# A change to a kernel

A Trainium2 kernel in raw Bass. Each change is traced through the code before it is run; then its result is given, and at the end why.

## The inputs

From the reference program:

~~~python
kernel_name = 'mk_metaformer_d1_conv_nhwc512_7bcb44'
~~~

The reference program's inputs, by name, type and shape:

~~~text
x: float32 [64, 14, 14, 512]
L0_conv_Wu: float32 [512, 1024]
L0_conv_bu: float32 [1024]
L0_conv_Wv: float32 [512, 1024]
L0_conv_bv: float32 [1024]
L0_conv_Wo: float32 [1024, 512]
L0_conv_bo: float32 [512]
L0_conv_rpe_pos_w: float32 [2, 512]
L0_conv_rpe_pos_b: float32 [512]
L0_conv_rpe_w1: float32 [512, 512]
L0_conv_rpe_b1: float32 [512]
L0_conv_rpe_w2: float32 [512, 512]
L0_conv_rpe_b2: float32 [512]
L0_conv_rpe_w3: float32 [512, 512]
L0_conv_rpe_b3: float32 [512]
L0_conv_rpe_out_w: float32 [512, 1024]
L0_conv_rpe_out_b: float32 [1024]
L0_ffn_fc1_w: float32 [2048, 512]
L0_ffn_fc1_b: float32 [2048]
L0_ffn_fc2_w: float32 [256, 2048]
L0_ffn_fc2_b: float32 [256]
~~~

## The kernel

This version passes the check below. Parts that the changes do not touch are left out, as marked.

~~~python
from contextlib import ExitStack
import numpy as np
import concourse.bass as bass
from concourse import mybir
F32 = mybir.dt.float32
F32R = mybir.dt.float32r
U32 = mybir.dt.uint32
ALU = mybir.AluOpType
ACT = mybir.ActivationFunctionType
P = 128
IMAGES, SIDE = 64, 14
POS = SIDE * SIDE
HALF = POS // 2
ROWS_HALF = SIDE // 2
TOKENS = IMAGES * POS
TILES = TOKENS // P
E = 512
EC = E // P
D = 1024
DC = D // P
HID = 2048
HC = HID // P
LL = E // 2
LC = LL // P
REL = 2 * SIDE - 1
NREL = REL * REL
W_REL = -(-NREL // 4) * 4
OT = -(-NREL // P)
CC = 16
# ... lines 30 to 36 stand in the diff
LN1_EPS, LN2_EPS, RMS_EPS = 1e-6, 1e-5, 1e-6
class Env:
    pass
def rel_mlp(nc, d, env):
    L = 4
    HW = W_REL // 2
    PIECE = 2048
    W1_BANKS = LC * HID // 512
    with ExitStack() as ctx:
        sb = lambda n, s, t=F32: ctx.enter_context(nc.sbuf_tensor(n, s, t))
        sem = lambda n: ctx.enter_context(nc.semaphore(n))
        pos = sb("pos", [3, W_REL])
        pos_w = sb("pos_w", [3, E])
        bias = sb("mlp_bias", [1, L - 1, E])
        gamma = sb("gamma", [P, OT])
        bout = sb("bout", [P, D])
        w = [[sb(f"mlp_w{p}{i}", [P, EC, E], F32R) for p in ("hi", "lo")] for i in range(2)]
        wout = env.wv
        H = [[sb(f"mlp_h{p}{i}", [P, EC, OT * P], F32R) for p in ("hi", "lo")] for i in range(2)]
        relu_sq = sb("mlp_relu_sq", [P, 2, 2, W_REL])
        relu, sq = relu_sq[:, 0], relu_sq[:, 1]
        T = sb("mlp_T", [P, OT * P])
        R = sb("mlp_R", [1, W_REL])
        ones = sb("ones", [P, 1])
        crms, cinv, coef = sb("mlp_crms", [P, OT]), sb("mlp_cinv", [P, OT]), sb("mlp_coef", [P, OT])
        interp = sb("interp", [P, EC, LL])
        fc1 = [relu_sq.rearrange("p a b n -> p (a b n)")[:, 0:HID], env.fc1_place]
        banks = [ctx.enter_context(nc.psum_tensor(f"mlp_ps{i}", [P, 512], F32)) for i in range(8)]
# ... lines 65 to 73 left out
        wv_staged, wv_hi = sem("wv_staged"), sem("wv_hi_done")
        rows = lambda name: d[name].rearrange("(k p) n -> p k n", p=P)
        pieces = [(rows(f"L0_conv_rpe_w{i + 1}"), w[i % 2][0][:], w[i % 2][1][:]) for i in range(L - 1)]
        for i in range(2):
            k = slice(i * EC // 2, (i + 1) * EC // 2)
            pieces.append((rows("L0_conv_rpe_out_w")[:, k, :], wout[0][:, k, :], wout[1][:, k, :]))
        staged = [sem(f"mlp_staged{i}") for i in range(len(pieces))]
        stage = [env.shared[:, i * PIECE:(i + 1) * PIECE].rearrange("p (k n) -> p k n", k=src.shape[1])
                 for i, (src, _, _) in enumerate(pieces)]
        SPLIT_AT = {(0, 1): 0, (1, 1): 1, (2, 0): 2, (2, 1): 3, (2, 3): 4}
        fed = interpolation().reshape(EC, P, LC, P).any(axis=(1, 3))
        last_fed = [max(k for k in range(EC) if fed[k, r]) for r in range(LC)]
        block = ctx.enter_context(nc.Block())
        half = lambda t, n: t[..., n * HW:(n + 1) * HW]
        @block.sync
        def _(sp):
            sp.dma_start(pos[:], d["rel_pos"]).then_inc(pos_loaded, 16)
            sp.dma_start(pos_w[0:2, :], d["L0_conv_rpe_pos_w"]).then_inc(pos_loaded, 16)
            sp.dma_start(pos_w[2:3, :], d["L0_conv_rpe_pos_b"].unsqueeze(0)).then_inc(pos_loaded, 16)
            for i in range(len(pieces)):
                sp.dma_start(stage[i], pieces[i][0]).then_inc(staged[i], 16)
                if i < L - 1:
                    sp.dma_start(bias[:, i, :], d[f"L0_conv_rpe_b{i + 1}"].unsqueeze(0)).then_inc(bias_loaded, 16)
            sp.dma_start(gamma[:], d["rel_gamma"]).then_inc(small_loaded, 16)
            b = d["L0_conv_rpe_out_b"]
            sp.dma_start(bout[:], bass.AP(b.tensor, 0, [[0, P], [1, D]])).then_inc(small_loaded, 16)
# ... lines 100 to 103 left out
            for i in range(2):
                sp.dma_start(env.xA[i][:], d["x"][i * P:(i + 1) * P, :]).then_inc(env.xA_loaded[i], 16)
# ... lines 106 to 108 left out
            for t in range(OT):
                sp.wait_ge(a_ready, 2 * (t + 1))
                n = min(P, NREL - t * P)
                dst = bass.AP(env.a_dram.tensor, t * P * CC, [[CC, n], [NREL * CC, CHUNKS], [1, CC]])
                sp.dma_start(dst, env.a_tile[0:n, t, :].rearrange("p (k c) -> p k c", c=CC)).then_inc(env.a_stored, 16)
# ... lines 114 to 116 left out
            for i in range(W1_BANKS):
                sp.wait_ge(w1_out[i % 2], i // 2 + 1)
                r, n = i // (HID // 512), i % (HID // 512)
                sp.dma_start(env.w1_dram[r * P:(r + 1) * P, n * 512:(n + 1) * 512], env.w1_tile[:, i, :]).then_inc(env.w1_stored, 16)
        @block.tensor
        def _(pe):
            def three(out, a, b, first, last):
                for i, (p, q) in enumerate(((0, 0), (0, 1), (1, 0))):
                    mm = nc.tensor.matmul(out, a[p], b[q], start=(first and i == 0), stop=(last and i == 2))
                return mm
            pe.wait_ge(pos_loaded, 48)
            for l in range(L):
                if l:
                    pe.wait_ge(w_lo, l)
                for m in range(EC):
                    use = EC * l + m
                    c = slice(m * P, (m + 1) * P)
# ... lines 134 to 137 left out
                    for n in range(2):
                        if l == 0:
                            nc.tensor.matmul(out[n], pos_w[:, c], half(pos, n), start=True, stop=True).then_inc(prod, 1)
                            continue
                        for k in range(EC):
                            if m == 0 and n == 0:
                                pe.wait_ge(lo_ready, EC * (l - 1) + k + 1)
                            three(out[n], [t[:, k, c] for t in w[(l - 1) % 2]], [half(t[:, k, 0:W_REL], n) for t in H[(l - 1) % 2]],
                                  k == 0, False)
                        if m == 0 and n == 0:
# ... lines 148 to 150 left out
                            for i in range(2):
                                if l > 1:
                                    pe.wait_ge(rooted, 2 * (l - 2) + i + 1)
                                nc.tensor.matmul(banks[6 + i][0:1, 0:HW], ones[:], half(T[:, 0:W_REL], i),
                                                 start=True, stop=True).then_inc(summed, 1)
                    if l:
# ... lines 157 to 159 left out
                        for n in range(2):
                            nc.tensor.matmul(out[n], bias[:, l - 1, c], half(R, n), start=False, stop=True).then_inc(prod, 1)
# ... lines 162 to 182 left out
            pe.wait_ge(a_ready, 2 * OT)
            pe.wait_ge(col_rooted, 1)
            for k in range(EC):
                pe.wait_ge(fc1_loaded[k % 2], 16 * (k // 2 + 1))
                for r in range(LC):
                    if fed[k, r]:
                        for n in range(HID // 512):
                            mm = nc.tensor.matmul(banks[HID // 512 * r + n][:], interp[:, k, r * P:(r + 1) * P], fc1[k % 2][:, n * 512:(n + 1) * 512],
# ... lines 191 to 196 left out
        def _(act):
            for l in range(L):
                if l:
                    for n in range(2):
# ... lines 201 to 203 left out
                        nc.scalar.activation(half(R, n), banks[6 + n][0:1, 0:HW], ACT.Sqrt, scale=1.0 / E).then_inc(rooted, 1)
                for m in range(EC):
# ... lines 206 to 210 left out
                    for dst in (relu[:, use % 2], H[l % 2][0][:, m]):
                        for n in range(2):
                            ins = nc.scalar.activation(half(dst, n), bank[n], ACT.Relu)
# ... lines 214 to 216 left out
                    for n in range(2):
                        ins = nc.scalar.activation(half(sq[:, use % 2], n), bank[n], ACT.Square)
                    ins.then_inc(squared, 1)
                    if (l, m) in SPLIT_AT:
                        i = SPLIT_AT[l, m]
                        act.wait_ge(staged[i], 16)
                        if i == 2:
                            act.wait_ge(prod, 2 * EC * 2)
                        nc.scalar.copy(pieces[i][1], stage[i]).then_inc(w_hi, 1)
            act.wait_ge(small_loaded, 48)
            act.wait_ge(w_lo, len(pieces))
            for t in range(OT):
                if t == 2:
                    act.wait_ge(col_summed, 1)
                    nc.scalar.activation(crms[:], banks[6][:, 0:OT], ACT.Sqrt, scale=1.0 / E).then_inc(col_rooted, 1)
                nc.scalar.activation(env.a_tile[:, t, :], bout[:], ACT.Copy, scale=gamma[:, t:t + 1]).then_inc(gb_ready, 1)
            act.wait_ge(wv_staged, 32)
            act.wait_ge(a_prod, 2 * OT)
            nc.scalar.copy(env.wv[0][:], env.wv_stage).then_inc(wv_hi, 1)
            for i in range(1, W1_BANKS, 2):
                act.wait_ge(w1_prod, i + 1)
                nc.scalar.copy(env.w1_tile[:, i, :], banks[i][:]).then_inc(w1_out[1], 1)
        @block.gpsimd
        def _(pool):
            for n, i in enumerate(SPLIT_AT.values()):
                pool.wait_ge(w_hi, n + 1)
                nc.gpsimd.tensor_tensor(pieces[i][2], stage[i], pieces[i][1].bitcast(F32), ALU.subtract).then_inc(w_lo, 1)
        @block.vector
        def _(dve):
            nc.vector.memset(ones[:], 1.0).then_inc(ones_set, 1)
            nc.vector.memset(T[:], E / P).then_inc(T_set, 1)
# ... lines 248 to 250 left out
            for l in range(L):
                for m in range(EC):
                    use = EC * l + m
                    dve.wait_ge(relu_ready, 2 * (use + 1))
                    nc.vector.tensor_tensor(H[l % 2][1][:, m, 0:W_REL], relu[:, use % 2], H[l % 2][0][:, m, 0:W_REL].bitcast(F32),
                                            ALU.subtract).then_inc(lo_ready, 1)
# ... lines 257 to 259 left out
                    elif m:
                        dve.wait_ge(added, use)
                    nc.vector.scalar_tensor_tensor(out=T[:, 0:W_REL], in0=T[:, 0:W_REL], scalar=RMS_EPS if m == 0 else 1.0,
# ... lines 263 to 269 left out
            for t in range(OT):
# ... lines 271 to 276 left out
            dve.wait_ge(wv_hi, 1)
            nc.vector.tensor_tensor(env.wv[1][:], env.wv_stage, env.wv[0][:].bitcast(F32), ALU.subtract)
# ... lines 279 to 281 left out
def values(nc, d, env):
    with ExitStack() as ctx:
        sb = lambda n, s, t=F32: ctx.enter_context(nc.sbuf_tensor(n, s, t))
        sem = lambda n: ctx.enter_context(nc.semaphore(n))
        (wvh, wvl), ident = env.wv, env.ident
        bvb = sb("bvb", [P, D])
        minus_half = sb("minus_halfA", [P, 1])
        step_in = sb("step_inA", [P, 1])
        x, x_loaded = env.xA, env.xA_loaded
        xn = [sb(f"xnA{i}", [P, E]) for i in range(2)]
        xth = [sb(f"xthA{i}", [P, E], F32R) for i in range(2)]
        xtl = [sb(f"xtlA{i}", [P, E], F32R) for i in range(2)]
        v = [sb(f"vA{i}", [P, D]) for i in range(2)]
        stat = [sb(f"statA{i}", [P, 6]) for i in range(2)]
        mv = [sb(f"mvA{i}", [P, 2]) for i in range(2)]
        var = [sb(f"varA{i}", [P, 1]) for i in range(2)]
        rstd = [sb(f"rstdA{i}", [P, 1]) for i in range(2)]
# ... lines 299 to 304 stand in the diff
        v_prod, v_pre, v_act = sem("v_prod"), sem("v_pre"), sem("v_act")
        block = ctx.enter_context(nc.Block())
        PAIRS = TILES // 2
        def first_pair(step):
            for s in range(2):
                step(0, s, True)
        def more_pairs(eng, step, lo, hi):
            with eng.Fori(lo, hi) as j:
                for s in range(2):
                    step(j, s, False)
        @block.sync
        def _(sp):
            def load(j, s, first):
# ... lines 318 to 333 stand in the diff
                    sp.wait_ge(env.a_stored, 16 * OT)
                    sp.wait_ge(env.w1_stored, 16 * LC * HID // 512)
# ... lines 336 to 341 stand in the diff
            pool.wait_ge(const_set, 1)
            def root(j, s, first):
                pool.wait_ge(var_ready, 2 * j + s + 1)
                if not first:
# ... lines 346 to 352 stand in the diff
                t = 2 * j + s
                dve.wait_ge(x_loaded[s], 16 * (j + 1) if not first else 16)
                nc.vector.bn_stats(stat[s][:], x[s][:]).then_inc(chain, 1)
                dve.wait_ge(chain, t + 1)
                nc.vector.memset(step_in[:], 0.0)
# ... lines 358 to 361 left out
                if not first:
                    dve.wait_ge(turned, t - 1)
                nc.vector.tensor_scalar(xn[s][:], x[s][:], mv[s][:, 0:1], rstd[s][:], ALU.subtract, ALU.mult).then_inc(normed, 1)
            def low(j, s, first):
                t = 2 * j + s
                dve.wait_ge(hi_ready, t + 1)
                if not first:
                    dve.wait_ge(v_prod, t - 1)
                nc.vector.tensor_tensor(xtl[s][:], psT[s][:], xth[s][:].bitcast(F32), ALU.subtract).then_inc(lo_ready, 1)
            def bias(j, s, first):
                t = 2 * j + s
                dve.wait_ge(v_prod, t + 1)
                if not first:
                    dve.wait_ge(v_stored[s], 16 * j)
                for n in range(2):
                    c = slice(n * 512, (n + 1) * 512)
# ... lines 378 to 389 left out
            with dve.Fori(1, PAIRS - 1) as j:
# ... lines 391 to 394 left out
            for s in range(2):
                bias(PAIRS - 1, s, False)
        @block.tensor
        def _(pe):
            def turn(j, s, first):
                t = 2 * j + s
                pe.wait_ge(normed, t + 1)
                if not first:
# ... lines 403 to 406 left out
            def project(j, s, first):
                t = 2 * j + s
                pe.wait_ge(lo_ready, t + 1)
                if not first:
                    pe.wait_ge(v_pre, 2 * (t - 1))
                parts = [(xth[s], wvh), (xth[s], wvl), (xtl[s], wvh)]
                for n in range(2):
                    for k in range(EC):
                        for i, (a, b) in enumerate(parts):
# ... lines 416 to 424 left out
            with pe.Fori(1, PAIRS - 1) as j:
# ... lines 426 to 428 left out
            for s in range(2):
                project(PAIRS - 1, s, False)
        @block.scalar
        def _(act):
            def high(j, s, first):
                t = 2 * j + s
                act.wait_ge(turned, t + 1)
                if not first:
                    act.wait_ge(v_prod, t - 1)
                nc.scalar.copy(xth[s][:], psT[s][:]).then_inc(hi_ready, 1)
            def silu(j, s, first):
# ... lines 440 to 443 left out
                act.dma_start(env.v_dram[bass.ds(t * P, P), :], v[s][:]).then_inc(v_stored[s], 16)
            high(0, 0, True)
            high(0, 1, True)
            with act.Fori(1, PAIRS) as j:
                for s in range(2):
                    high(j, s, False)
                    silu(j - 1, s, False)
            for s in range(2):
# ... lines 452 to 462 stand in the diff
        sp.dma_start(env.T[par][p * SIDE:(p + 1) * SIDE].rearrange("q (r s) c -> q r (s c)", r=TROWS),
                     src.rearrange("o q r f -> (o q) r f")).then_inc(env.T_loaded[par], 16)
def token_pairs(rows, g, nt):
    return rows[bass.ds(g * GT * P, nt * P), :].rearrange("(t p e) c -> p t (e c)", p=P, e=2)
def in_pairs(t, nt):
    return t[:, 0:nt, :].rearrange("p (t e) c -> p t (e c)", e=2)
def convolve(nc, d, env):
    VCH = D // VC
    TPV = VC // CC
    HQ = CC // 2
    BANKS = HQ // 2
    with ExitStack() as ctx:
        sb = lambda n, s, t=F32: ctx.enter_context(nc.sbuf_tensor(n, s, t))
# ... lines 476 to 485 stand in the diff
        @block.sync
        def _(sp):
            def store_y(n, par):
                for h in range(2):
                    dst = env.y_dram.rearrange("(n h q) (b p) -> n h b q p", h=2, q=HQ, p=POS)[bass.ds(n, 1), h]
                    sp.dma_start(dst.rearrange("o b q p -> (o b) q p"), y[par][h * IMAGES:(h + 1) * IMAGES]).then_inc(y_stored[par], 16)
            def chunk(j, s, tt, first, last):
                n = 2 * TPV * j + TPV * s + tt
                if not (first and n < 2):
                    sp.wait_ge(bank_ready, BANKS * (n - 1))
                    load_T(sp, nc, env, n, tt % 2)
                if 2 <= tt < 2 + V_PIECES:
                    if s == 0:
                        load_v(sp, nc, env, j, 1, tt - 2)
                    elif not last:
                        load_v(sp, nc, env, j + 1, 0, tt - 2)
                if not (first and n < 2):
# ... lines 503 to 518 stand in the diff
                        chunk(j, s, tt, False, False)
            for s in range(2):
                for tt in range(TPV):
                    chunk(VCH // 2 - 1, s, tt, False, True)
            for n in (CHUNKS - 2, CHUNKS - 1):
# ... lines 524 to 529 left out
        def _(pe):
            def chunk(j, s, tt, first):
                n = 2 * TPV * j + TPV * s + tt
                par = tt % 2
                if tt == 0:
                    pe.wait_ge(v_loaded[s], 2 * V_PIECES * 16 * (j + 1))
                pe.wait_ge(T_loaded[par], ROWS_HALF * 16 * (TPV * j + TPV // 2 * s + tt // 2 + 1))
                for h in range(2):
                    for qq in range(BANKS):
                        bank = ps[par * BANKS + qq]
                        if h == 0 and not (first and n < 2):
                            pe.wait_ge(out_dve if qq % 2 == 0 else out_act, BANKS // 2 * (n - 2) + qq // 2 + 1)
                        for q in (2 * qq, 2 * qq + 1):
                            for kh in range(2):
                                c = h * HQ + q
                                mm = nc.tensor.matmul(bank[h * IMAGES:(h + 1) * IMAGES, (q % 2) * POS:(q % 2 + 1) * POS],
                                                      v[s][:, kh, :, tt * CC + c],
                                                      T[par][:, kh * HALF:kh * HALF + POS, c],
                                                      start=(kh == 0), stop=(kh == 1))
                        if h == 1:
                            mm.then_inc(bank_ready, 1)
            for s in range(2):
                for tt in range(TPV):
                    chunk(0, s, tt, True)
            with pe.Fori(1, VCH // 2) as j:
                for s in range(2):
                    for tt in range(TPV):
                        chunk(j, s, tt, False)
        def evacuate(eng, copy, done, odd):
            def chunk(j, s, tt, first):
                n = 2 * TPV * j + TPV * s + tt
                par = tt % 2
                if not (first and n < 2):
                    eng.wait_ge(y_stored[par], 32 * (TPV * j + TPV // 2 * s + tt // 2))
                for qq in range(odd, BANKS, 2):
                    eng.wait_ge(bank_ready, BANKS * n + qq + 1)
                    copy(y[par][:, 2 * qq:2 * qq + 2, ::-1],
                         ps[par * BANKS + qq][:, 0:2 * POS].rearrange("p (q n) -> p q n", q=2)).then_inc(done, 1)
            for s in range(2):
                for tt in range(TPV):
                    chunk(0, s, tt, True)
            with eng.Fori(1, VCH // 2) as j:
                for s in range(2):
                    for tt in range(TPV):
# ... lines 574 to 589 stand in the diff
    GP = G // 2
    YR, HR = 4, 3
    with ExitStack() as ctx:
        sb = lambda n, s, t=F32: ctx.enter_context(nc.sbuf_tensor(n, s, t))
        psum = lambda n: ctx.enter_context(nc.psum_tensor(n, [P, 512], F32))
        sem = lambda n: ctx.enter_context(nc.semaphore(n))
        ident, x, x_loaded = env.ident, env.x, env.x_loaded
        bu, b1 = sb("bu", [P, DC]), sb("b1", [P, HC])
        bo, b2 = sb("bo", [P, E]), sb("b2", [P, LL])
        minus_half = sb("minus_half", [P, GT])
        step_in, half_col, warm = sb("step_in", [P, 1]), sb("half_col", [P, 1]), sb("warm", [P, 2])
        xn, x1, r = (sb(n, [P, GT, E]) for n in ("xn", "x1", "r"))
# ... lines 602 to 606 left out
        llh, lll = sb("llh", [P, LC, GP], F32R), sb("lll", [P, LC, GP], F32R)
# ... lines 608 to 621 left out
        xn_ready, turned, xth_ready, xtl_ready, bo_added = (sem(n) for n in ("xn_ready", "turned", "xth_ready", "xtl_ready", "bo_added"))
# ... lines 623 to 629 left out
        staged = [sem(f"w_staged{i}") for i in range(2)]
        w_hi, w_lo = sem("w_hi"), sem("w_lo")
        block = ctx.enter_context(nc.Block())
# ... lines 633 to 636 left out
        for src, (hi, lo) in ((d["L0_conv_Wo"], env.wo), (env.w1_dram, env.w1), (d["fc2_wT"], env.w2)):
            src = src.rearrange("(k p) n -> p k n", p=P)
            for i in range(2):
                k = slice(i * src.shape[1] // 2, (i + 1) * src.shape[1] // 2)
                pieces.append((src[:, k, :], hi[:, k, :], lo[:, k, :]))
        WO = 2
        def stage(i):
# ... lines 644 to 655 left out
        def _(sp):
            def load_constants():
                for t, name in ((bu, "bu"), (b1, "b1")):
                    sp.dma_start(t[:], d[name]).then_inc(const_loaded, 16)
                for t, name, n in ((bo, "L0_conv_bo", E), (b2, "L0_ffn_fc2_b", LL)):
                    sp.dma_start(t[:], bass.AP(d[name].tensor, 0, [[0, P], [1, n]])).then_inc(const_loaded, 16)
            def load_x(g, nt):
                sp.dma_start(in_pairs(x, nt), token_pairs(x_rows, g, nt)).then_inc(x_loaded, 16)
            def load_y(g, m, nt):
                sp.dma_start(y[:, m % YR, 0:nt * P], env.y_dram[m * P:(m + 1) * P, bass.ds(g * G, nt * P)]).then_inc(y_loaded[m % YR], 16)
            for i, (src, _, _) in enumerate(pieces):
                if i == WO:
# ... lines 668 to 672 left out
                sp.dma_start(stage(i), src).then_inc(staged[i % 2], 16)
            def step(g, cur, prev, last, nxt, age):
                if last:
                    sp.wait_ge(out_ready, GT // 2 * (g - 2) + last // 2)
                    sp.dma_start(token_pairs(out_rows, g - 2, last), in_pairs(r, last)).then_inc(out_stored, 16)
                if cur:
                    for m in range(YR, DC):
                        sp.wait_ge(z_made, DC * g + m - YR + 1)
                        load_y(g, m, cur)
                if nxt:
                    for m in range(YR):
                        sp.wait_ge(z_made, DC * g + m + YR + 1)
                        load_y(g + 1, m, nxt)
                    sp.wait_ge(bo_added, GT * g + cur)
                    load_x(g + 1, nxt)
            iterations(sp, step)
            sp.wait_ge(out_stored, 16 * GROUPS)
        @block.gpsimd
        def _(pool):
            nc.gpsimd.memset(minus_half[:], -0.5).then_inc(half_set, 1)
            pool.wait_ge(half_set, 1)
            def first_norm(g, nt):
                pool.wait_ge(var1_ready, g + 1)
# ... lines 696 to 698 left out
            def step(g, cur, prev, last, nxt, age):
# ... lines 700 to 702 left out
                for i in range(GT):
                    if i % 2 and i < prev:
                        pool.wait_ge(s_ready, GT * (g - 1) + i + 1)
                        if age >= 2:
                            pool.wait_ge(rest_ready, g - 1)
                        nc.gpsimd.tensor_tensor(s4[:, i // 2, :], s[:, i - 1, :], s[:, i, :], ALU.add).then_inc(s4_ready, 1)
                    if i < cur:
                        if i == 0:
                            pool.wait_ge(xn_ready, GT * g + cur)
                            if age == 0:
# ... lines 713 to 715 left out
                        nc.gpsimd.tensor_tensor(x1[:, i, :], x[:, i, :], bo[:], ALU.add).then_inc(bo_added, 1)
                if nxt:
                    first_norm(g + 1, nxt)
            iterations(pool, step)
        @block.tensor
        def _(pe):
            def turn(g, i, age):
                pe.wait_ge(xn_ready, GT * g + i + 1)
                if age:
# ... lines 725 to 728 left out
            def three(out, a, b, first, last):
                for i, (p, q) in enumerate(((0, 0), (0, 1), (1, 0))):
                    mm = nc.tensor.matmul(out, a[p], b[q], start=(first and i == 0), stop=(last and i == 2))
                return mm
            def step(g, cur, prev, last, nxt, age):
                n, pairs = cur * P, prev * P // 2
                def make_u(m):
                    if m == 0:
                        pe.wait_ge(xtl_ready, GT * g + cur)
                    if m >= 2:
                        pe.wait_ge(u_ready, DC * g + m - 1)
                    elif age >= 2:
                        pe.wait_ge(h_act, 2 * HC * (g - 1))
                    for k in range(EC):
                        c = slice(m * P, (m + 1) * P)
                        mm = three(work[m % 2][:, 0:n], [w[:, k, c] for w in env.wu], [t[:, k, 0:n] for t in (xth, xtl)],
                                   k == 0, k == EC - 1)
                    mm.then_inc(u_prod, 1)
                def make_ll():
                    pe.wait_ge(s4_ready, GT // 2 * (g - 1) + prev // 2)
                    if age >= 2:
                        pe.wait_ge(lln_ready, g - 1)
                    for t in range(prev // 2):
                        for c in range(LC):
# ... lines 753 to 755 left out
                def use_z(q):
                    if age == 0 and q == 0:
                        pe.wait_ge(w_lo, WO)
                    pe.wait_ge(zl_ready, DC * g + q + 1)
                    for i in range(cur):
                        t = slice(i * P, (i + 1) * P)
# ... lines 762 to 764 left out
                        elif i == cur - 1:
                            mm.then_inc(wo_used, 1)
                def make_h(m):
                    if age == 1 and m == 0:
# ... lines 769 to 773 left out
                    elif cur:
# ... lines 775 to 777 left out
                    for k in range(LC):
                        c = slice(m * P, (m + 1) * P)
                        mm = three(work[m % 2][:, 0:pairs], [w[:, k, c] for w in env.w1], [t[:, k, 0:pairs] for t in (llh, lll)],
                                   k == 0, k == LC - 1)
                    mm.then_inc(h_prod, 1)
                def use_h(q):
                    pe.wait_ge(hl_ready, HC * (g - 1) + q + 1)
                    for t in range(prev // 2):
                        c = slice(t * P, (t + 1) * P)
# ... lines 787 to 789 left out
                for m in range(DC):
                    if cur:
# ... lines 792 to 794 left out
                    if cur and m >= 1:
# ... lines 796 to 799 left out
                if cur:
                    use_z(DC - 1)
                for m in range(2, HC):
                    if m >= HC - GT and m - (HC - GT) < nxt:
# ... lines 804 to 814 left out
        def _(act):
            def high(g, i):
                act.wait_ge(turned, GT * g + i + 1)
                nc.scalar.copy(xth[:, :, i * P:(i + 1) * P], acc[i][:].rearrange("p (k t) -> p k t", k=EC)).then_inc(xth_ready, 1)
            def split_high(i):
                act.wait_ge(staged[i % 2], 16 * (i // 2 + 1))
                nc.scalar.copy(pieces[i][1], stage(i)).then_inc(w_hi, 1)
            for i in range(WO):
# ... lines 823 to 827 left out
            def high_ll(g, pairs):
                act.wait_ge(ll_prod, g)
                nc.scalar.copy(llh[:, :, 0:pairs], ffn[1][:].rearrange("p (c t) -> p c t", c=LC)[:, :, 0:pairs]).then_inc(llh_ready, 1)
            def step(g, cur, prev, last, nxt, age):
                n, pairs = cur * P, prev * P // 2
                if cur:
                    for m in range(DC):
                        act.wait_ge(u_prod, DC * g + m + 1)
                        if age or m >= 2:
                            act.wait_ge(zl_ready, DC * g + m - 1)
                        nc.scalar.activation(u[:, m % 2, 0:n], work[m % 2][:, 0:n], ACT.Silu, bias=bu[:, m:m + 1]).then_inc(u_ready, 1)
                        if age == 0 and WO + m < len(pieces):
                            split_high(WO + m)
# ... lines 841 to 843 left out
                for m in range(HC):
                    if m >= HC - GT and m - (HC - GT) < nxt:
                        high(g + 1, m - (HC - GT))
                    if prev:
                        act.wait_ge(h_prod, HC * (g - 1) + m + 1)
                        if age >= 2 or m >= 2:
                            act.wait_ge(hl_ready, HC * (g - 1) + m - 1)
                        if age >= 2 or m >= HR:
                            act.wait_ge(h_used, HC * (g - 1) + m - HR + 1)
                        for dst in (hf[:, m % 2, 0:pairs], hh[:, m % HR, 0:pairs]):
                            nc.scalar.activation(dst, work[m % 2][:, 0:pairs], ACT.Gelu, bias=b1[:, m:m + 1]).then_inc(h_act, 1)
                if nxt:
# ... lines 856 to 858 left out
        def _(dve):
            def statistics(g, lo, hi, src, stat, done):
                for i in range(lo, hi):
                    nc.vector.bn_stats(stat[:, i, :], src[:, i, :]).then_inc(done, 1)
            def variances(g, nt, stat, stats, mv, means, var, eps, done):
# ... lines 864 to 868 left out
                nc.vector.tensor_scalar(var[:, 0:nt], mv[:, 0:nt, 1], eps, None, ALU.add).then_inc(done, 1)
            def norm(i):
                nc.vector.tensor_scalar(xn[:, i, :], x[:, i, :], mv1[:, i, 0:1], rstd1[:, i:i + 1],
                                        ALU.subtract, ALU.mult).then_inc(xn_ready, 1)
            def low(g, i):
                dve.wait_ge(xth_ready, GT * g + i + 1)
                t = slice(i * P, (i + 1) * P)
                nc.vector.tensor_tensor(xtl[:, :, t], acc[i][:].rearrange("p (k t) -> p k t", k=EC),
                                        xth[:, :, t].bitcast(F32), ALU.subtract).then_inc(xtl_ready, 1)
            def second_norm(g, i, age):
                if age >= 2 and i == 0:
                    dve.wait_ge(s4_ready, GT // 2 * g)
                if i == 0:
                    dve.wait_ge(rstd2_ready, g + 1)
                    if age >= 2:
                        dve.wait_ge(out_stored, 16 * g)
                nc.vector.tensor_scalar(r[:, i, :], x1[:, i, :], mv2[:, i, 0:1], rstd2[:, i:i + 1],
                                        ALU.subtract, ALU.mult).then_inc(xn2_ready, 1)
# ... lines 887 to 891 left out
            dve.wait_ge(x_loaded, 16)
            statistics(0, 0, GT, x, stat1, stats1)
            variances(0, GT, stat1, stats1, mv1, means1, var1, LN1_EPS, var1_ready)
            dve.wait_ge(rstd1_ready, 1)
            for i in range(GT):
                norm(i)
# ... lines 898 to 907 stand in the diff
            nc.vector.tensor_scalar(b2[:], b2[:], 0.5, None, ALU.mult).then_inc(b2_halved, 1)
            dve.wait_ge(b2_halved, 1)
            def next_norm(g, nt, stage):
                if stage in (0, 1):
                    if stage == 0:
                        dve.wait_ge(x_loaded, 16 * (g + 1))
                    statistics(g, 2 * stage, min(2 * stage + 2, nt), x, stat1, stats1)
                elif stage == 2:
                    variances(g, nt, stat1, stats1, mv1, means1, var1, LN1_EPS, var1_ready)
                else:
                    if stage == 3:
                        dve.wait_ge(rstd1_ready, g + 1)
                        dve.wait_ge(turned, GT * g)
                    for i in range(2 * (stage - 3), min(2 * (stage - 3) + 2, nt)):
                        norm(i)
            def first_sum(g, i):
                dve.wait_ge(acc_ready, GT * g + i + 1)
                dve.wait_ge(bo_added, GT * g + i + 1)
                nc.vector.tensor_tensor(x1[:, i, :], acc[i][:], x1[:, i, :], ALU.add).then_inc(x1_ready, 1)
            NORM_AT = (4, 5, 6, 8, 9)
            def add_sum(g, t):
                blocks = r[:, 2 * t:2 * t + 2, :].rearrange("p e (c w) -> p e c w", w=2)
                add = lln[:, t, :].unsqueeze(1).unsqueeze(3).broadcast_to([P, 2, LL, 2])
                nc.vector.tensor_tensor(blocks, blocks, add, ALU.add).then_inc(out_ready, 1)
            def step(g, cur, prev, last, nxt, age):
                n, pairs = cur * P, prev * P // 2
                for m in range(DC):
# ... lines 935 to 939 left out
                    if cur:
# ... lines 941 to 948 left out
                        elif age:
                            dve.wait_ge(acc_ready, GT * g)
                        nc.vector.tensor_copy(zh[:, m % 2, 0:n], z).then_inc(zh_ready, 1)
                        dve.wait_ge(zh_ready, DC * g + m + 1)
                        nc.vector.tensor_tensor(zl[:, m % 2, 0:n], z, zh[:, m % 2, 0:n].bitcast(F32), ALU.subtract).then_inc(zl_ready, 1)
                        if age == 0 and WO + m < len(pieces):
                            split_low(WO + m)
                    if prev:
                        if 0 < m < 3:
                            dve.wait_ge(x1_ready, GT * (g - 1) + prev)
                            statistics(g - 1, 2 * m - 2, min(2 * m, prev), x1, stat2, stats2)
                            if m == 2:
                                variances(g - 1, prev, stat2, stats2, mv2, means2, var2, LN2_EPS, var2_ready)
                        elif 3 <= m < 3 + prev:
                            second_norm(g - 1, m - 3, age)
                        if m == DC - 1:
                            dve.wait_ge(llh_ready, g)
                            nc.vector.tensor_tensor(lll[:, :, 0:pairs], ffn[1][:].rearrange("p (c t) -> p c t", c=LC)[:, :, 0:pairs],
                                                    llh[:, :, 0:pairs].bitcast(F32), ALU.subtract).then_inc(lll_ready, 1)
# ... lines 968 to 973 left out
                for m in range(HC):
                    if prev:
                        dve.wait_ge(h_act, 2 * (HC * (g - 1) + m + 1))
                        if age >= 2 or m >= HR:
                            dve.wait_ge(h_used, HC * (g - 1) + m - HR + 1)
                        nc.vector.tensor_tensor(hl[:, m % HR, 0:pairs], hf[:, m % 2, 0:pairs], hh[:, m % HR, 0:pairs].bitcast(F32),
                                                ALU.subtract).then_inc(hl_ready, 1)
                    if m < cur:
                        first_sum(g, m)
                    if nxt and m in NORM_AT:
                        next_norm(g + 1, nxt, NORM_AT.index(m))
                    if m >= HC - GT and m - (HC - GT) < nxt:
                        low(g + 1, m - (HC - GT))
                if prev:
                    dve.wait_ge(h_used, HC * g)
                    dve.wait_ge(rest_ready, g)
                    for t in range(prev // 2):
                        ins = nc.vector.scalar_tensor_tensor(out=lln[:, t, :], in0=ffn[t][:, 0:LL], scalar=0.5, in1=lln[:, t, :],
# ... lines 992 to 994 left out
def metaformer(nc, d):
    env = Env()
    env.a_dram = nc.dram_tensor("rel_kernel", [CHUNKS, NREL, CC], F32).ap()
    env.v_dram = nc.dram_tensor("v_scratch", [TOKENS, D], F32).ap()
    env.y_dram = nc.dram_tensor("y_scratch", [D, TOKENS], F32).ap()
    env.a_rows = bass.AP(env.a_dram.tensor, 0, [[NREL * CC, CHUNKS], [REL * CC, ROWS_HALF], [CC, SIDE], [REL * CC, TROWS], [1, SIDE * CC]])
    env.w1_dram = nc.dram_tensor("w1_scratch", [LL, HID], F32).ap()
    with ExitStack() as ctx:
        sem = lambda n: ctx.enter_context(nc.semaphore(n))
        env.a_stored, env.w1_stored = sem("a_stored"), sem("w1_stored")
        env.v_loaded, env.T_loaded = ([sem(f"{n}_loaded{i}") for i in range(2)] for n in ("v", "T"))
        env.x_loaded = sem("x_loaded")
        env.xA_loaded = [sem(f"xA_loaded{i}") for i in range(2)]
# ... lines 1008 to 1015 stand in the diff
            env.wv_stage = place(OT * D + LC * HID, EC * D).rearrange("p (k n) -> p k n", n=D)
# ... lines 1017 to 1029 stand in the diff
        groups(nc, d, env)
def interpolation():
    at = np.linspace(0.0, 1.0, E, dtype=np.float32) * np.float32(LL - 1)
    i0 = np.clip(np.floor(at).astype(np.int32), 0, LL - 2)
    w = at - i0.astype(np.float32)
    interp = np.zeros((E, LL), np.float32)
    interp[np.arange(E), i0] = np.float32(1.0) - w
    interp[np.arange(E), i0 + 1] = w
    return interp
def constants():
    c = {"ident": np.eye(P, dtype=np.float32)}
    c["half_interpT"] = interpolation() * np.float32(0.5)
    away = (SIDE - 1 - np.arange(REL)).astype(np.float32)
# ... lines 1043 to 1045 left out
    gamma = np.zeros(OT * P, np.float32)
    gamma[:NREL] = g
    c["rel_gamma"] = np.ascontiguousarray(gamma.reshape(OT, P).T)
    return c
def kernel(**inputs):
# ... lines 1051 to 1053 left out
    arrays["x"] = arrays["x"].reshape(TOKENS, E)
    cols = lambda a, n: np.ascontiguousarray(np.asarray(a).reshape(n, P).T)
    arrays["bu"] = cols(arrays.pop("L0_conv_bu"), DC)
    arrays["b1"] = cols(arrays.pop("L0_ffn_fc1_b"), HC)
    arrays["fc1_wT"] = np.ascontiguousarray(arrays.pop("L0_ffn_fc1_w").T)
    arrays["fc2_wT"] = np.ascontiguousarray(arrays.pop("L0_ffn_fc2_w").T)
# ... lines 1060 to 1062 left out
    d["out"] = nc.dram_tensor("out", (TOKENS, E), F32, kind="ExternalOutput").ap()
    metaformer(nc, d)
    r = run_bass_kernel_spmd(nc, [{"in_" + n: a for n, a in arrays.items()}], core_ids=[0])
    return r.results[0]["out"].reshape(IMAGES, SIDE, SIDE, E)
~~~

## The check

Each version is built for the chip and then run in the instruction-level simulator with its race detector on. The run must end, and the outputs must be finite and agree with the reference within bounds. A version can fail by a data race, a semaphore race, a deadlock, NaN or inf, wrong values, a read of memory that it has not written, or a refusal by the build. The simulator fills memory that was never written with NaN and refuses most reads of bytes that still belong to an earlier tile.

## Change 1, to the kernel above

~~~diff
--- before.py
+++ after.py
@@ -30,7 +30,8 @@
 CHUNKS = D // CC
 VC = P
 V_PIECES = 4
-IP = IMAGES // V_PIECES
+FIRST_PIECES = (0, 20, 40, 58, IMAGES)
+MORE_PIECES = tuple(range(0, IMAGES + 1, IMAGES // V_PIECES))
 TROWS = ROWS_HALF + SIDE
 GT = 4
 GROUPS = -(-TILES // GT)
@@ -299,6 +300,9 @@
         psT = [ctx.enter_context(nc.psum_tensor(f"psTA{i}", [P, E], F32)) for i in range(2)]
         psV = [[ctx.enter_context(nc.psum_tensor(f"psVA{i}{n}", [P, 512], F32)) for n in range(2)] for i in range(2)]
         b_loaded, const_set = sem("bv_loaded"), sem("constA")
+        WU_PARTS = EC
+        wu_stage = env.x.rearrange("p i c -> p (i c)").rearrange("p (k n) -> p k n", n=D)
+        wu_staged, wu_hi, wu_lo = sem("wu_staged"), sem("wu_hi_done"), sem("wu_lo_done")
         v_stored = [sem(f"vA_stored{i}") for i in range(2)]
         chain, mean_ready, var_ready, rstd_ready = sem("chainA"), sem("meanA"), sem("varA"), sem("rstdA")
         normed, turned, hi_ready, lo_ready = sem("normedA"), sem("turnedA"), sem("hiA"), sem("loA")
@@ -318,16 +322,18 @@
                 sp.wait_ge(normed, 2 * j + s - 1)
                 sp.dma_start(x[s][:], d["x"][bass.ds((2 * j + s) * P, P), :]).then_inc(x_loaded[s], 16)
             def first_v(piece):
-                stored = -(-(piece + 1) * IP * POS // P)
+                stored = tiles_of(piece)
                 for s in range(2):
                     sp.wait_ge(v_stored[s], 16 * ((stored + 1 - s) // 2))
-                load_v(sp, nc, env, 0, 0, piece)
-            LATER = 8
+                load_v(sp, nc, env, 0, 0, piece, FIRST_PIECES)
+            def tiles_of(piece):
+                return -(-FIRST_PIECES[piece + 1] * POS // P)
+            LATER = 6
             b = d["L0_conv_bv"]
             sp.dma_start(bvb[:], bass.AP(b.tensor, 0, [[0, P], [1, D]])).then_inc(b_loaded, 16)
             done = 1
             for piece in range(V_PIECES):
-                upto = min((-(-(piece + 1) * IP * POS // P) + LATER) // 2, PAIRS)
+                upto = min((tiles_of(piece) + LATER) // 2, PAIRS)
                 more_pairs(sp, load, done, upto)
                 done = upto
                 if piece == 0:
@@ -336,6 +342,13 @@
                 first_v(piece)
                 if piece < 2:
                     load_T(sp, nc, env, piece, piece)
+                    if piece:
+                        sp.wait_ge(wu_lo, WU_PARTS // 2)
+                    src = d["L0_conv_Wu"].rearrange("(k p) n -> p k n", p=P)[:, piece * EC // 2:(piece + 1) * EC // 2, :]
+                    sp.dma_start(wu_stage, src).then_inc(wu_staged, 16)
+                elif piece == 2:
+                    sp.wait_ge(wu_lo, WU_PARTS)
+                    sp.dma_start(in_pairs(env.x, GT), token_pairs(d["x"], 0, GT)).then_inc(env.x_loaded, 16)
         @block.gpsimd
         def _(pool):
             nc.gpsimd.memset(minus_half[:], -0.5).then_inc(const_set, 1)
@@ -346,7 +359,21 @@
                     pool.wait_ge(normed, 2 * j + s - 1)
                 nc.gpsimd.tensor_tensor(rstd[s][:], var[s][:], minus_half[:], ALU.pow).then_inc(rstd_ready, 1)
             first_pair(root)
-            more_pairs(pool, root, 1, PAIRS)
+            done = 1
+            for i in range(WU_PARTS):
+                upto = (20 if i < WU_PARTS // 2 else 30) + 2 * (i % (WU_PARTS // 2))
+                more_pairs(pool, root, done, upto)
+                done = upto
+                pool.wait_ge(wu_staged, 16 * (2 * i // WU_PARTS + 1))
+                k = slice(i * EC // WU_PARTS, (i + 1) * EC // WU_PARTS)
+                staged = wu_stage[:, i % (WU_PARTS // 2), :].unsqueeze(1)
+                nc.gpsimd.tensor_copy(env.wu[0][:, k, :], staged).then_inc(wu_hi, 1)
+                root(upto, 0, False)
+                pool.wait_ge(wu_hi, i + 1)
+                nc.gpsimd.tensor_tensor(env.wu[1][:, k, :], staged, env.wu[0][:, k, :].bitcast(F32), ALU.subtract).then_inc(wu_lo, 1)
+                root(upto, 1, False)
+                done = upto + 1
+            more_pairs(pool, root, done, PAIRS)
         @block.vector
         def _(dve):
             def norm(j, s, first):
@@ -452,11 +479,12 @@
                 silu(PAIRS - 1, s, False)
             for s in range(2):
                 act.wait_ge(v_stored[s], 16 * PAIRS)
-def load_v(sp, nc, env, j, s, piece):
+def load_v(sp, nc, env, j, s, piece, bounds=MORE_PIECES):
+    b0, b1 = bounds[piece:piece + 2]
     for kh in range(2):
         src = env.v_dram.rearrange("(b q) c -> q b c", q=POS)[
-            kh * HALF:(kh + 1) * HALF, piece * IP:(piece + 1) * IP, bass.ds((2 * j + s) * VC, VC)]
-        sp.dma_start(env.v[s][:, kh, piece * IP:(piece + 1) * IP, :], src).then_inc(env.v_loaded[s], 16)
+            kh * HALF:(kh + 1) * HALF, b0:b1, bass.ds((2 * j + s) * VC, VC)]
+        sp.dma_start(env.v[s][:, kh, b0:b1, :], src).then_inc(env.v_loaded[s], 16)
 def load_T(sp, nc, env, n, par):
     for p in range(ROWS_HALF):
         src = env.a_rows[bass.ds(n, 1), p]
@@ -476,10 +504,8 @@
         sem = lambda n: ctx.enter_context(nc.semaphore(n))
         env.v.append(sb("vB1", [HALF, 2, IMAGES, VC]))
         v, T, v_loaded, T_loaded = env.v, env.T, env.v_loaded, env.T_loaded
-        stage = env.x.rearrange("p i c -> p (i c)").rearrange("p (k n) -> p k n", n=D)
         y = [sb(f"yB{i}", [P, HQ, POS]) for i in range(2)]
         ps = [ctx.enter_context(nc.psum_tensor(f"psB{i}", [P, 512], F32)) for i in range(2 * BANKS)]
-        wu_staged, wu_hi, wu_lo = sem("wu_staged"), sem("wu_hi_done"), sem("wu_lo_done")
         y_stored = [sem(f"yB_stored{i}") for i in range(2)]
         bank_ready, out_dve, out_act = sem("bank_ready"), sem("y_out_dve"), sem("y_out_act")
         block = ctx.enter_context(nc.Block())
@@ -503,16 +529,9 @@
                     sp.wait_ge(out_dve, BANKS // 2 * (n - 1))
                     sp.wait_ge(out_act, BANKS // 2 * (n - 1))
                     store_y(n - 2, tt % 2)
-            for i in range(2):
-                if i:
-                    sp.wait_ge(wu_lo, i)
-                src = d["L0_conv_Wu"].rearrange("(k p) n -> p k n", p=P)[:, i * EC // 2:(i + 1) * EC // 2, :]
-                sp.dma_start(stage, src).then_inc(wu_staged, 16)
             for s in range(2):
                 for tt in range(TPV):
                     chunk(0, s, tt, True, False)
-            sp.wait_ge(wu_lo, 2)
-            sp.dma_start(in_pairs(env.x, GT), token_pairs(d["x"], 0, GT)).then_inc(env.x_loaded, 16)
             with sp.Fori(1, VCH // 2 - 1) as j:
                 for s in range(2):
                     for tt in range(TPV):
@@ -574,16 +593,9 @@
                         chunk(j, s, tt, False)
         @block.vector
         def _(dve):
-            for i in range(2):
-                k = slice(i * EC // 2, (i + 1) * EC // 2)
-                dve.wait_ge(wu_hi, i + 1)
-                nc.vector.tensor_tensor(env.wu[1][:, k, :], stage, env.wu[0][:, k, :].bitcast(F32), ALU.subtract).then_inc(wu_lo, 1)
             evacuate(dve, nc.vector.tensor_copy, out_dve, 0)
         @block.scalar
         def _(act):
-            for i in range(2):
-                act.wait_ge(wu_staged, 16 * (i + 1))
-                nc.scalar.copy(env.wu[0][:, i * EC // 2:(i + 1) * EC // 2, :], stage).then_inc(wu_hi, 1)
             evacuate(act, nc.scalar.copy, out_act, 1)
 def groups(nc, d, env):
     G = GT * P
@@ -898,10 +910,9 @@
             def split_low(i):
                 dve.wait_ge(w_hi, i + 1)
                 nc.vector.tensor_tensor(pieces[i][2], stage(i), pieces[i][1].bitcast(F32), ALU.subtract).then_inc(w_lo, 1)
-            split_low(0)
             for i in range(GT):
                 low(0, i)
-            for i in range(1, WO):
+            for i in range(WO):
                 split_low(i)
             nc.vector.memset(half_col[:], 0.5).then_inc(col_set, 1)
             dve.wait_ge(const_loaded, 16 * CONSTS)
@@ -1008,8 +1019,7 @@
         parts = lambda n, s, **side: [ctx.enter_context(nc.sbuf_tensor(f"{n}_{part}", s, F32R, **side)) for part in ("hi", "lo")]
         env.ident = ctx.enter_context(nc.sbuf_tensor("ident", [P, P], F32, side="right"))
         with ExitStack() as first:
-            sb = lambda n, s, t=F32: first.enter_context(nc.sbuf_tensor(n, s, t))
-            shared = env.shared = sb("v_chunk0", [P, 2 * IMAGES * VC])
+            shared = env.shared = first.enter_context(nc.sbuf_tensor("v_chunk0", [P, 2 * IMAGES * VC], F32))
             place = lambda at, n: shared[:, at:at + n]
             env.a_tile = place(0, OT * D).rearrange("p (t n) -> p t n", n=D)
             env.w1_tile = place(OT * D, LC * HID).rearrange("p (i n) -> p i n", n=512)
@@ -1017,13 +1027,13 @@
             env.fc1_place = place(OT * D + LC * HID + EC * D, HID)
             env.v = [shared[0:HALF, :].rearrange("p (h b c) -> p h b c", h=2, c=VC)]
             with ExitStack() as second:
-                env.wv = [second.enter_context(nc.sbuf_tensor(n, [P, EC, D], F32R, side="right")) for n in ("wv_hi", "wv_lo")]
-                env.xA = [second.enter_context(nc.sbuf_tensor(f"xA{i}", [P, E], F32, side="right")) for i in range(2)]
+                env.wv = [second.enter_context(nc.sbuf_tensor(n, [P, EC, D], F32R)) for n in ("wv_hi", "wv_lo")]
+                env.xA = [second.enter_context(nc.sbuf_tensor(f"xA{i}", [P, E], F32)) for i in range(2)]
                 rel_mlp(nc, d, env)
-                env.T = [sb(f"T{i}", [HALF, TROWS * SIDE, CC]) for i in range(2)]
+                env.x = ctx.enter_context(nc.sbuf_tensor("x", [P, GT, E], F32, side="right"))
+                env.wu = parts("wu", [P, EC, D], side="right")
+                env.T = [first.enter_context(nc.sbuf_tensor(f"T{i}", [HALF, TROWS * SIDE, CC], F32, side="right")) for i in range(2)]
                 values(nc, d, env)
-            env.x = ctx.enter_context(nc.sbuf_tensor("x", [P, GT, E], F32, side="right"))
-            env.wu = parts("wu", [P, EC, D], side="right")
             convolve(nc, d, env)
         env.wo = parts("wo", [P, DC, E])
         env.w1, env.w2 = parts("w1", [P, LC, HID]), parts("w2", [P, HC, LL])
~~~

### Trace

1. The diff, hunk by hunk.
- Constants: `IP` becomes `FIRST_PIECES` (0, 20, 40, 58, 64) and `MORE_PIECES` (0, 16, 32, 48, 64).
- `values` head: `wu_stage` as a view of `env.x`; semaphores `wu_staged`, `wu_hi`, `wu_lo` move in.
- `values` sync: `tiles_of`, `LATER` 8 to 6, two Wu loads and the first x load added.
- `values` gpsimd: root loop cut at four places, with copy and subtract into `env.wu` between.
- `load_v`: image bounds from a parameter.
- `convolve`: Wu load, copy and subtract removed from sync, scalar and vector.
- `groups` vector: `split_low(0)` moves behind the `low(0, i)` loop.
- `metaformer`: `wv`, `xA` go to the left side; `x`, `wu`, `T` go right and exist before `values`.

2. Sizes. IMAGES = 64 and POS = 196, so TOKENS = 12544, TILES = 98 and PAIRS = 49. EC = 4, hence `WU_PARTS` = 4. `tiles_of` gives ceil(20·196/128) = 31, ceil(40·196/128) = 62, ceil(58·196/128) = 89, and 98. The load limits `upto` are (31+6)//2 = 18, 68//2 = 34, 95//2 = 47, and min(52, 49) = 49.

3. Do the shape changes in `load_v` hold? `env.v[s][:, kh, b0:b1, :]` and the source take the same image range. Four pieces still cover 0 to 64, with two increments each, so the consumer's `2 * V_PIECES * 16 * (j + 1)` still counts 128 per chunk. The default `MORE_PIECES` has five bounds, 0 to 64 in steps of 16, as before.

4. Is enough of v stored before each first piece is read? Piece 0 needs tiles 0 to 30. `16 * ((stored + 1 - s) // 2)` gives 16·16 for s = 0 and 16·15 for s = 1, which covers 16 even and 15 odd tiles. Piece 1 gives 31 and 31, covering tiles 0 to 61. Each slot's stores have their own semaphore. The counts match the reads.

5. Space during `values`: ident 512, shared 65536, wv 32768, xA 4096, x 8192, wu 32768, T 2·18816 = 37632, and locals about 24900: about 206400 bytes. `convolve` in the passing code already holds ident, shared, x, wu, T, `vB1` 65536 and y 12544, which is 222720. The new sum is smaller. The right-side frees (T above wu above x) come off in stack order.

6. Are the pool operands legal? `wu_stage[:, i % 2, :].unsqueeze(1)` is [P, 1, 1024], as is `env.wu[0][:, i:i+1, :]`. Both lie in SBUF, which GpSimd may use. `tensor_copy` is a listed GpSimd operation. The hi value is read after `pool.wait_ge(wu_hi, i + 1)`, so the copy has completed.

7. First block of the pool program, i = 0. `upto` = 20: roots for pairs 1 to 19 run, then `pool.wait_ge(wu_staged, 16)`. The sync engine issues that load after loading pairs 1 to 17 and after `first_v(0)`, which needs tile 30, that is pair 15, stored. Pair 15's silu comes after `high(16, s)` on scalar, so pair 16 must be normalised; roots 16 to 19 precede the pool's wait. Loads 18 and 19 come after the Wu DMA on sync, and nothing on sync before that DMA needs root 20. This first handshake closes: `wu_staged` reaches 16 and pool goes on. Then i = 1 waits again for 16 at pair 22, already met.

8. Second half, i = 2. `upto = 30 + 2 * 0` = 30. `done` after i = 1 is 23, so `more_pairs(pool, root, 23, 30)` runs roots for pairs 23 to 29. Next stands `pool.wait_ge(wu_staged, 16 * (2 * i // WU_PARTS + 1))`: 2·2//4 = 1, so the value is 32. The root of pair 30 is `root(upto, 0, False)`, after this wait.

9. What raises `wu_staged` to 32? Only the second `sp.dma_start(wu_stage, src).then_inc(wu_staged, 16)`, in trip `piece` = 1. In that trip sync first runs `more_pairs(sp, load, 18, 34)`, then `first_v(1)`, then `load_T`, then the wait on `wu_lo` for 2, then the DMA.

10. Can sync get through the loads? `load(j, s)` waits `normed` for `2 * j + s - 1`. Load (31, 0) waits for 61, that is tiles 0 to 60 normalised. Tile 60 is pair 30, s = 0. Load (33, 1) would wait for 66, pair 32 included.

11. Can tile 60 be normalised without pool? The `normed` increment is on `tensor_scalar(xn[s][:], x[s][:], mv[s][:, 0:1], rstd[s][:], ...)`, and `rstd` is written only by pool's `root`, which increments `rstd_ready`. DVE's wait on `rstd_ready` lies in left-out lines 358 to 361, but this operand has no other producer. So tile 60 needs `root(30, 0)`.

12. The cycle: pool before `root(30, 0)` waits for `wu_staged` 32; sync must first pass load (31, 0), which waits for `normed` 61; DVE's norm of tile 60 waits for `rstd_ready` 61; that increment belongs to `root(30, 0)`. Could another path break it? `first_v(1)` makes it worse: it asks for tiles 60 and 61 to be stored, again pair 30. The `wu_lo` wait for 2 is met by i = 0 and 1 and plays no part. No other instruction increments `wu_staged`, and sync waits are taken in program order. No interleaving escapes.

13. The rest, briefly. The x load at `piece` 2 comes after `wu_lo` 4, so its overwrite of `wu_stage` is ordered. The removed waits in `convolve` went away with their increments. In `groups`, `split_low(0)` then `split_low(1)` keep the order of `w_hi`, and nothing printed needs `w_lo` before `low(0, i)`.

14. Weighing: addresses, counts and space hold, and the first Wu half is handed over properly. The second half is asked for at pair 30, whereas its load is issued only after tile 61 is stored. The stall is certain on every schedule, and no earlier fault was found. The forecast is that the run stops with pool, sync and vector waiting on each other in `values`.

Verdict before the run: it deadlocks (chance of passing: 3 in 100).

### Result

The version deadlocked.

~~~text
DeadlockException: Deadlock detected!
simulate(): machine quiescent with 6 timeline(s) still parked — deadlock:
  Core 0: DVE waits for PL, PL waits for SP, SP waits for DVE.
  The program has branches, so an instruction said to be still to come may never run.
  Core 0: DVE is stuck at I-1415 (RegisterAlu, just before kernel.py:391): rstdA (Sem153) is 60 and must be >= 61. PL I-1284 (TensorTensor, kernel.py:360) would add 1, but comes 2 instructions after I-1281, where PL is stuck; 7 more instructions would add to it.
  Core 0: PL is stuck at I-1281 (TensorCopy, kernel.py:370): wu_staged (Sem145) is 16 and must be >= 32. SP I-1128 (DMACopy, kernel.py:348) would add 16, but comes 16 instructions after I-10435, where SP is stuck.
  Core 0: SP is stuck at I-10435 (FusedRegOps, just before kernel.py:323): normedA (Sem154) is 60 and must be >= 61. DVE I-1417 (TensorScalarPtr, kernel.py:391) adds 1 on each pass of its loop, and DVE is stuck in that loop at I-1415; 1 more instruction would add to it.
  Core 0: PE is stuck at I-1583 (RegisterAlu, just before kernel.py:432): normedA (Sem154) is 60 and must be >= 61. DVE I-1417 (TensorScalarPtr, kernel.py:391) adds 1 on each pass of its loop, and DVE is stuck in that loop at I-1415; 1 more instruction would add to it.
  Core 0: ACT is stuck at I-1698 (RegisterAlu, just before kernel.py:465): turnedA (Sem155) is 60 and must be >= 61. PE I-1588 (Matmult, kernel.py:432) adds 1 on each pass of its loop, and PE is stuck in that loop at I-1583; 1 more instruction would add to it.
~~~

## Trying a fix

Step 12 of the trace found this cycle. PL's `wu_staged` at 16 of 32, DVE's `rstdA` at 60 of 61 and SP's `normedA` at 60 of 61 are its three waits. PE's `normedA` and ACT's `turnedA` stalls follow. Pool must finish more roots before that second wait.

~~~diff
--- before.py
+++ after.py
@@ -362,5 +362,5 @@
             done = 1
             for i in range(WU_PARTS):
-                upto = (20 if i < WU_PARTS // 2 else 30) + 2 * (i % (WU_PARTS // 2))
+                upto = (20 if i < WU_PARTS // 2 else 36) + 2 * (i % (WU_PARTS // 2))
                 more_pairs(pool, root, done, upto)
                 done = upto
~~~

Pool now roots pairs up to 35 first. Before the second Wu load, sync needs pair 32 normalised for load (33, 1) and pair 30 stored, likely needing no root beyond 32. Loads 34 and 35 follow that DMA. The last subtracts fall at pairs 36 and 38, and sync's later wait for `wu_lo` 4 needs no root past them. Space is unchanged. The remaining risk is a hidden fault in `groups`. Chance of passing: 88 in 100.

The patched version passed the check.

The run confirms that with pool's first wait for `wu_staged` 32 set at pair 36 the handover closes and no race or wrong value follows; no chip ran the patched version. The patch cures the fault and keeps the whole change; it gives up only the earlier place of the second half's copies. Another place is sync, which could issue the second Wu load, with its wait for `wu_lo` 2, between load (22, 1) and load (31, 0); that was not run.

## Why change 1 failed

Each queue takes its waits in program order, as the code and the message show, so a wait before a root holds back every later root. The passing kernel ran `more_pairs(pool, root, 1, PAIRS)` with no wait for a Wu load in it. A chip would hang too, since the Trainium skill's page on hangs names unsatisfiable semaphore waits as a cause (not run).

The trace in hindsight. Steps 8 to 12 decided it and hold. Step 11 leaned on left-out lines for DVE's wait on `rstd_ready`, though it argued from the operand; the message settles that wait. Step 7's claim that the first handshake closes is settled too, because pool got past its waits for 16. Step 13's remarks on `convolve` and `groups` were still open when the failing run stopped in `values`; the patched version ran through both and passed, which bears them out. The same pass agrees with steps 3 to 6 on pieces, stored tiles, space and operands.

To carry over. When side work with a wait is put into an engine's producing loop, compare the trip at which it waits with the trip that the signalling queue must first pass. Every increment from the waiting engine which that queue needs before its signal, directly or through other engines, has to come ahead of the wait in the waiting engine's program.
